# A change to a kernel

A Trainium2 kernel in raw Bass. Each change is traced through the code before it is run; then its result is given, and at the end why.

## The kernel

This version passes the check below. Parts that the changes do not touch are left out, as marked.

~~~python
import concourse.bass as bass
from concourse import mybir
from contextlib import ExitStack
def xattn_lora_moe_kernel(
    nc: bass.Bass,
    x_in: bass.AP,
    xT_in: bass.AP,
    ctx_in: bass.AP,
    ctxT_in: bass.AP,
    wT_in: bass.AP,
    bT_in: bass.AP,
    out: bass.AP,
):
    f32 = mybir.dt.float32
    f32r = mybir.dt.float32r
    u8 = mybir.dt.uint8
    u32 = mybir.dt.uint32
    ALU = mybir.AluOpType
    ACT = mybir.ActivationFunctionType
    AX = mybir.AxisListType
    P = 128
    NT, _, D = x_in.shape
    NB, _, _, M = ctxT_in.shape
    ER, O = bT_in.shape
    WC = wT_in.shape[2]
    LR = WC - O
    E = LR - ER
    R = ER // E
    C = D // P
    HC = C // 2
    H = 512
    TPB = NT // NB
    CW = ctx_in.shape[2]
    T2 = 2 * P
    XS = 8
    XF = 4
    XA = 5
    Q = 4
    QP = P // Q
    DQ = D // Q
    EQ = E // Q
    TS = 2
    QS = Q // TS
    EPS = 1e-5
    SCALING = 2.0
    SCALE = float(D) ** -0.5
    MASKED = 1e30
    assert D == 2 * H and O == 2 * H and M * 2 == P and ER == P and TPB % XS == 0
    SIDE = WC // 6 * 2
    W0 = O - 2 * SIDE
    GROUPS = [(0, W0 + LR), (W0 + LR, SIDE), (W0 + LR + SIDE, SIDE)]
    OUTS = [(0, W0), (W0, SIDE), (W0 + SIDE, SIDE)]
    G = len(GROUPS)
    WPARTS = 4
    CP = C // WPARTS
    LAST = (NB - 1, TPB - 1)
    def count(tile, per, more=0):
        b, j = tile
        return b * (TPB * per) + (j * per + more)
    def after(tile, n):
        return (tile[0], tile[1] + n)
    def exists(tile):
        return not isinstance(tile[0], int) or tile[0] * TPB + tile[1] < NT
    def turned_on_pe(tile, n):
        return isinstance(tile[0], int) and tile[0] * TPB + tile[1] < n
    def slot(tile):
        return tile[1] % XS
    def pairs(tile, per, more=0):
        b, j = tile
        return b * (TPB // 2 * per) + (j // 2 * per + more)
    stack = ExitStack()
    with stack:
        def sb(name, shape, dt=f32):
            return stack.enter_context(nc.sbuf_tensor(name, shape, dt))
        def ps(name, shape):
            return stack.enter_context(nc.psum_tensor(name, shape, f32))
        def sem(name):
            return stack.enter_context(nc.semaphore(name))
        w_hi = sb("w_hi", [P, C, WC], f32r)
        w_lo = sb("w_lo", [P, C, WC], f32r)
        b_hi = sb("b_hi", [P, O], f32r)
        b_lo = sb("b_lo", [P, O], f32r)
        w_raw = [sb(f"w_raw{i}", [P, C, GROUPS[0][1]]) for i in range(2)]
        b_raw = w_raw[1][:, 0:3, :].rearrange("p c n -> p (c n)")[:, 0:O]
        ctxT = sb("ctxT", [P, C, 2 * M], f32r)
        ctx_hi = sb("ctx_hi", [P, D], f32r)
        ctx_lo = sb("ctx_lo", [P, D], f32r)
        ctx_raw = sb("ctx_raw", [P, CW])
        mask_raw = ctx_raw[:, D:CW].bitcast(u8)
        ctxT_raw = sb("ctxT_raw", [P, C, M])
        ctxT_centred = sb("ctxT_centred", [P, C, M])
        ctx_sum = sb("ctx_sum", [P, M])
        mask_f = sb("mask_f", [P, M])
        mask_bias = sb("mask_bias", [P, M])
        any_valid = sb("any_valid", [P, 1])
        x_first = sb("x_first", [P, XF, D])
        xn = sb("xn", [P, D])
        xq = sb("xq", [P, Q, DQ])
        xT_raw = sb("xT_raw", [P, 2, 2, C, P])
        xT_parts = sb("xT_parts", [P, 2, 2, C, P], f32r)
        xT_hi = xT_parts[:, 0]
        xT_lo = xT_parts[:, 1]
        sT = sb("sT", [P, T2])
        x2T = sb("x2T", [P, C, P])
        xT2_hi = sb("xT2_hi", [P, 2, C, P], f32r)
        xT2_lo = sb("xT2_lo", [P, 2, C, P], f32r)
        ident = sb("ident", [P, P])
        one_dth = sb("one_dth", [P, P])
        iota8 = sb("iota8", [P, E])
        neg_half = sb("neg_half", [P, 1])
        eps_sum = sb("eps_sum", [P, 1])
# ... lines 112 to 157 left out
        def x(tile):
            i = slot(tile) - XF
            if i < 0:
                return x_first[:, slot(tile), :]
            return x_rest[i][:, :, :].rearrange("p c n -> p (c n)")[:, x_from[i]:x_from[i] + D]
        def base_bank(tile, g):
            return base_ps[g][tile[1] % len(base_ps[g])]
        def lr_ps(tile):
            return base_bank(tile, 0)[:, W0:W0 + LR]
        def first_x2T(tile, i):
            if tile == (0, 0):
                return base_bank(tile, 1 + i)[:, :]
            return base_bank(tile, 0)[:, :] if i == 0 else h_ps[:, :]
        def first_e(i):
            return e_split[:, :].rearrange("p (r j) -> p j r", j=Q)[:, 2 * i:2 * i + 2, :]
        def by_blocks(t):
            return t.rearrange("p (j r) -> p j r", r=QP)
        def half(t, i):
            return t[:, i * H:(i + 1) * H]
        def chunks(t, i):
            return t[:, i * HC:(i + 1) * HC, :].rearrange("p c n -> p (c n)")
        def w_columns(t, g):
            c0, n = GROUPS[g]
            return t[:, :, c0:c0 + n]
        def w_part(t, g, r):
            return w_columns(t, g)[:, r * CP:(r + 1) * CP, :]
        def raw_part(g, r):
            return w_raw[g % 2][:, r * CP:(r + 1) * CP, 0:GROUPS[g][1]]
# ... lines 186 to 188 left out
        ctxT_loaded = sem("ctxT_loaded")
        ctxT_rest_loaded = sem("ctxT_rest_loaded")
        xT_rest_loaded = [sem(f"xT_rest_loaded{i}") for i in range(2)]
        x_rest_loaded = [sem(f"x_rest_loaded{i}") for i in range(2)]
        ctx_loaded = sem("ctx_loaded")
        ctx_rest_loaded = sem("ctx_rest_loaded")
        first_ctx_half = sem("first_ctx_half")
        first_xT_half = sem("first_xT_half")
        w_loaded = [[sem(f"w_loaded{g}_{r}") for r in range(WPARTS)] for g in range(G)]
        b_loaded = sem("b_loaded")
        CONSTANTS = E + 4
        constants_ready = sem("constants_ready")
        ident_zeroed = sem("ident_zeroed")
        waits_alone = sem("waits_alone")
        tables_loaded = sem("tables_loaded")
        w_hi_done = [sem(f"w_hi_done{g}") for g in range(G)]
        w_split = [[sem(f"w_split{g}_{r}") for r in range(WPARTS)] for g in range(G)]
        b_hi_done = sem("b_hi_done")
        b_split = sem("b_split")
        ctx_sum_done = sem("ctx_sum_done")
        ctx_mean_done = sem("ctx_mean_done")
        ctx_centred = sem("ctx_centred")
        ctxT_hi_done = sem("ctxT_hi_done")
        ctxT_split = sem("ctxT_split")
        ctx_hi_done = sem("ctx_hi_done")
        ctx_split = sem("ctx_split")
        mask_step = sem("mask_step")
        ln1_step = sem("ln1_step")
        var_eps1_done = sem("var_eps1_done")
        rstd1_done = sem("rstd1_done")
        xT_hi_done = sem("xT_hi_done")
        xT_split = sem("xT_split")
        first_sT_done = sem("first_sT_done")
        first_sT_copied = sem("first_sT_copied")
        first_ln1_step = sem("first_ln1_step")
        first_xn_half = sem("first_xn_half")
        sT_done = sem("sT_done")
        sT_copied = sem("sT_copied")
        scores_done = sem("scores_done")
        softmax_step = sem("softmax_step")
# ... lines 229 to 259 left out
        FREE = 2 * G
        out_done = sem("out_done")
        block = stack.enter_context(nc.Block())
        def w_low(engine, g, r):
            engine.wait_ge(w_hi_done[g], r + 1)
            engine.tensor_tensor(w_part(w_lo, g, r), raw_part(g, r), w_part(w_hi, g, r).bitcast(f32),
                                 ALU.subtract).then_inc(w_split[g][r], 1)
        def first_ctx_low(engine, i, done):
            engine.wait_ge(ctx_hi_done, 1)
            engine.tensor_tensor(half(ctx_lo, i), half(ctx_raw, i), half(ctx_hi, i).bitcast(f32),
                                 ALU.subtract).then_inc(done, 1)
        def ctx_low(engine, b):
            engine.wait_ge(ctx_hi_done, b + 1)
            engine.tensor_tensor(ctx_lo[:, :], ctx_raw[:, 0:D], ctx_hi[:, :].bitcast(f32),
                                 ALU.subtract).then_inc(ctx_split, 1)
        @block.sync
        def _(sp):
            def load_x(tile):
                b, j = tile
                sp.dma_start(x(tile), x_in[b * TPB + j]).then_inc(x_loaded[slot(tile)], 16)
            def load_xT(tile):
                b, j = tile
                k = j // 2 % 2
                for i in range(2):
                    sp.dma_start(xT_raw[:, k, i], xT_in[b * TPB + (j + i)]).then_inc(xT_loaded[k][i], 16)
            def load_ctx(b):
                sp.dma_start(ctx_raw[:, :], ctx_in[b]).then_inc(ctx_loaded, 16)
            def load_w(g, r):
                sp.dma_start(raw_part(g, r), w_part(wT_in, g, r)).then_inc(w_loaded[g][r], 16)
            def load_ctxT(b):
                sp.dma_start(ctxT_raw[:, :, :], ctxT_in[b]).then_inc(ctxT_loaded, 16)
            def store(tile):
                b, j = tile
                sp.wait_ge(out_done, count(tile, G, FREE + G))
                sp.dma_start(out[b * TPB + j], x(tile)).then_inc(stored[slot(tile)], 16)
            def exchange(tile):
                sp.wait_ge(xn_done, count(tile, 1, 1))
                for a in range(Q):
                    sp.dma_start(xq[a * QP:(a + 1) * QP, :, :],
                                 xn[:, a * DQ:(a + 1) * DQ]).then_inc(xq_loaded, 16)
            sp.dma_start(ctxT_raw[:, 0:HC, :], ctxT_in[0][:, 0:HC, :]).then_inc(ctxT_loaded, 16)
            sp.dma_start(xT_raw[:, 0, 0, 0:HC, :], xT_in[0][:, 0:HC, :]).then_inc(xT_loaded[0][0], 16)
            sp.dma_start(x((0, 0))[:, 0:H], x_in[0][:, 0:H]).then_inc(x_loaded[0], 16)
            sp.dma_start(ctx_raw[:, 0:H], ctx_in[0][:, 0:H]).then_inc(ctx_loaded, 16)
            sp.dma_start(xT_raw[:, 0, 1, 0:HC, :], xT_in[1][:, 0:HC, :]).then_inc(xT_loaded[0][1], 16)
            sp.dma_start(x((0, 1))[:, 0:H], x_in[1][:, 0:H]).then_inc(x_loaded[1], 16)
# ... lines 306 to 321 left out
            def h_exchange(tile):
                sp.wait_ge(hq_done, count(tile, 1, 1 - 2))
                for i in range(Q):
                    sp.dma_start(h[:, i * QP:(i + 1) * QP], hq[i * QP:(i + 1) * QP, :]).then_inc(h_loaded, 16)
            def e_exchange(tile):
                sp.wait_ge(eq_done, count(tile, 1, 1 - 5))
                for i in range(Q):
                    sp.dma_start(e_raw[:, i * QP:(i + 1) * QP], eq[i * QP:(i + 1) * QP, :]).then_inc(e_loaded, 16)
            def s_exchange(tile):
                sp.wait_ge(sq_done, pairs(tile, 1, 1 - 3))
                for i in range(Q):
                    sp.dma_start(s_raw[:, i].rearrange("p k c -> p (k c)"),
                                 sq[i * QP:(i + 1) * QP, :]).then_inc(s_loaded, 16)
            def step(tile, first=False):
                b, j = tile
                if exists(after(tile, 2)) and not first:
                    exchange(after(tile, 2))
                if exists(after(tile, 3)) and not first and not turned_on_pe(after(tile, 3), 5):
                    e_exchange(after(tile, 3))
                store(tile)
                if exists(after(tile, 1)) and not first:
                    h_exchange(after(tile, 1))
                if exists(after(tile, XA)):
                    bx, jx = after(tile, XA)
                    if not isinstance(b, int) or b > 0 or jx >= XS:
                        sp.wait_ge(stored[jx % XS], b * (16 * TPB // XS) + 16 * (jx // XS))
                    elif jx == XF + 1:
                        sp.wait_ge(b_split, 1)
                    load_x(after(tile, XA))
                if first:
                    sp.wait_ge(xT_split, pairs((0, 2), 2, 2))
                    load_xT((0, 6))
                if j % 2 == 0 and exists(after(tile, 4)) and not first:
                    s_exchange(after(tile, 4))
                if j % 2 == 1 and exists(after(tile, 7)):
                    sp.wait_ge(xT_split, pairs(after(tile, 3), 2, 2))
                    load_xT(after(tile, 7))
                if j == 1 and exists((b, TPB)):
                    sp.wait_ge(ctx_split, b + 1)
                    sp.wait_ge(mask_step, b * 3 + 3)
                    load_ctx(b + 1)
                    sp.wait_ge(ctx_centred, b + 1)
                    load_ctxT(b + 1)
            for j in range(TPB):
                step((0, j), first=(j == 0))
            with sp.Fori(1, NB - 1) as b:
                for j in range(TPB):
                    step((b, j))
            for j in range(TPB - 1):
                step((NB - 1, j))
            for g in range(G):
                o0, n = OUTS[g]
                sp.wait_ge(out_done, count(LAST, G, FREE + g + 1))
                sp.dma_start(out[NT - 1][:, o0:o0 + n], x(LAST)[:, o0:o0 + n]).then_inc(stored[slot(LAST)], 16)
            for s in range(XS):
                sp.wait_ge(stored[s], 16 * NT // XS + (16 * (G - 1) if s == slot(LAST) else 0))
        @block.gpsimd
        def _(pool):
            pool.memset(one_dth[:, :], 1.0 / D).then_inc(constants_ready, 1)
            pool.memset(ident[:, :], 0.0).then_inc(ident_zeroed, 1)
            pool.wait_ge(ident_zeroed, 1)
            pool.affine_select(out=ident[:, :], in_=ident[:, :], compare_op=ALU.not_equal, fill=1.0,
                               base=0, pattern=[[-1, P]], channel_multiplier=1).then_inc(constants_ready, 1)
            pool.memset(neg_half[:, :], -0.5).then_inc(constants_ready, 1)
            pool.memset(eps_sum[:, :], EPS * D).then_inc(constants_ready, 1)
            for e in range(E):
                pool.memset(iota8[:, e:e + 1], float(e)).then_inc(constants_ready, 1)
            pool.wait_ge(constants_ready, CONSTANTS)
            def norm1(tile):
                pool.wait_ge(ln1_step, count(tile, 2, 2))
                pool.tensor_tensor(var_eps1[:, :], sum_sq1[:, :], eps_sum[:, :], ALU.add).then_inc(var_eps1_done, 1)
                pool.wait_ge(var_eps1_done, count(tile, 1, 1))
                pool.tensor_tensor(rstd1[:, :], var_eps1[:, :], neg_half[:, :], ALU.pow).then_inc(rstd1_done, 1)
            def norm2(tile):
                pool.wait_ge(ln2_step, count(tile, 4, 4))
                pool.tensor_tensor(rstd2[:, :], var_eps2[:, :], neg_half[:, :], ALU.pow).then_inc(rstd2_done, 1)
                pool.wait_ge(neg_mean2_done, count(tile, 1, 1))
                pool.wait_ge(rstd2_done, count(tile, 1, 1))
                pool.tensor_tensor(shift2[:, :], neg_mean2[:, :], rstd2[:, :], ALU.mult).then_inc(shift2_done, 1)
            def step(tile):
                if exists(after(tile, 3)):
                    norm1(after(tile, 3))
                if exists(after(tile, 2)):
                    norm2(after(tile, 2))
            norm1((0, 0))
            first_ctx_low(pool, 0, first_ctx_half)
            pool.wait_ge(xT_split, 2)
            w_low(pool, 0, 0)
            norm2((0, 0))
            norm1((0, 1))
            pool.wait_ge(x2T_hi_done, 1)
            w_low(pool, 0, 3)
            pool.wait_ge(w_split[1][3], 1)
            w_low(pool, 1, 2)
            norm2((0, 1))
            pool.wait_ge(h_done, 1)
            w_low(pool, 2, 0)
            norm1((0, 2))
            norm1((0, 3))
            norm2((0, 2))
            norm1((0, 4))
            norm2((0, 3))
            for j in range(2, TPB):
                step((0, j))
            with pool.Fori(1, NB - 1) as b:
                for j in range(TPB):
                    step((b, j))
            for j in range(TPB):
                step((NB - 1, j))
        @block.scalar
        def _(act):
            def ctxT_high(b):
                act.wait_ge(ctx_centred, b + 1)
                act.copy(ctxT[:, :, 0:M], ctxT_centred[:, :, :]).then_inc(ctxT_hi_done, 1)
            def ctx_high(b):
                act.wait_ge(ctx_loaded, b * 16 + 16)
                if isinstance(b, int) and b == 0:
                    act.wait_ge(ctx_rest_loaded, 16)
                act.wait_ge(readout_done, count((b, 0), 2))
                act.copy(ctx_hi[:, :], ctx_raw[:, 0:D]).then_inc(ctx_hi_done, 1)
            def norm1_mean(tile):
                b, j = tile
                xs = x(tile)
                junk = x2T[:, :, :].rearrange("p c n -> p (c n)")
                act.wait_ge(x_loaded[slot(tile)], b * (16 * TPB // XS) + 16 * (j // XS + 1))
                if isinstance(b, int) and tile == (0, 0):
                    act.wait_ge(x_rest_loaded[0], 16)
                act.wait_ge(rstd1_done, count(tile, 1))
                if not isinstance(b, int) or b > 0 or j > 1:
                    act.wait_ge(x2T_split, count(tile, 2, -4))
                act.activation(junk, xs, ACT.Identity, scale=-1.0 / D, accum_out=neg_mean1[:, :]).then_inc(ln1_step, 1)
            def norm1_squares(tile):
                xs = x(tile)
                junk = x2T[:, :, :].rearrange("p c n -> p (c n)")
                act.wait_ge(ln1_step, count(tile, 2, 1))
                act.activation(junk, xs, ACT.Square, bias=neg_mean1[:, :], accum_out=sum_sq1[:, :]).then_inc(ln1_step, 1)
            def xT_high(tile, i):
# ... lines 459 to 463 left out
                act.wait_ge(sT_done, pairs(tile, 1))
                act.copy(xT_hi[:, i], xT_raw[:, k, i]).then_inc(xT_hi_done, 1)
            def sT_copy(tile):
                act.wait_ge(sT_done, pairs(tile, 1, 1))
                act.wait_ge(scores_done, count(tile, 1))
                act.copy(sT[:, :], s_ps[:, 0:T2]).then_inc(sT_copied, 1)
            def softmax_exp(tile):
                act.wait_ge(softmax_step, count(tile, 5, 3))
# ... lines 472 to 478 left out
            def eT_copy(tile):
                act.wait_ge(e_loaded, count(tile, 16 * Q, 16 * Q * (1 - 5)))
                act.wait_ge(readout_done, count(tile, 2))
                act.copy(eT[:, :], e_raw).then_inc(eT_copied, 1)
            def first_softmax_exp(tile):
                act.wait_ge(softmax_step, count(tile, 5, 3))
# ... lines 485 to 490 left out
            def first_eT_copy(tile):
                act.wait_ge(eT_done, count(tile, 1, 1))
                act.wait_ge(readout_done, count(tile, 2))
                act.copy(eT[:, :], et_ps).then_inc(eT_copied, 1)
            def norm2(tile):
                act.wait_ge(shift2_done, count(tile, 1, 1))
                act.wait_ge(x2T_done, count(tile, TS))
                act.activation(xn[:, :], x(tile), ACT.Identity, bias=shift2[:, :],
                               scale=rstd2[:, :]).then_inc(xn_done, 1)
            def x2T_high(tile):
                act.wait_ge(x2T_done, count(tile, TS, TS))
                for i in range(2):
                    act.copy(chunks(xT2_hi[:, tile[1] % 2], i), chunks(x2T, i)).then_inc(x2T_hi_done, 1)
            def gate_exp(tile):
                act.wait_ge(router_step, count(tile, 7, 1))
                act.activation(gate_num[:, :], top8[:, 0:1], ACT.Exp, bias=top8[:, 1:2],
                               scale=-1.0).then_inc(gate_exp_done, 1)
            def hT_high(tile):
                act.wait_ge(h_loaded, count(tile, 16 * Q, 16 * Q * (1 - 2)))
                act.wait_ge(base_done, count(tile, G))
                act.copy(hT_hi[:, :], h[:, :]).then_inc(hT_hi_done, 1)
            def first_hT_high(tile):
                act.wait_ge(hT_done, count(tile, 1, 1))
                act.copy(hT_hi[:, :], h_ps[:, 0:P]).then_inc(hT_hi_done, 1)
            def first_sT_copy():
                act.wait_ge(first_sT_done, 1)
                act.copy(sT[:, 0:P], s_ps[:, 0:P]).then_inc(first_sT_copied, 1)
            def second_sT_copy():
                act.wait_ge(sT_done, 1)
                act.copy(sT[:, P:T2], s_ps[:, P:T2]).then_inc(sT_copied, 1)
            def first_norm2(tile):
                act.wait_ge(shift2_done, count(tile, 1, 1))
                act.wait_ge(x2T_done, count(tile, TS))
                for i, done in enumerate([first_xn_half, xn_done]):
                    act.activation(half(xn, i).rearrange("p (c a n) -> p a c n", a=Q, n=QP),
                                   x(tile).rearrange("p (a c n) -> p a c n", a=Q, n=QP)[:, :, i * HC:(i + 1) * HC],
                                   ACT.Identity, bias=shift2[:, :], scale=rstd2[:, :]).then_inc(done, 1)
            def first_x2T_high(tile):
                for i in range(2):
                    act.wait_ge(x2T_done, count(tile, TS, i + 1))
                    act.copy(chunks(xT2_hi[:, tile[1] % 2], i), first_x2T(tile, i)).then_inc(x2T_hi_done, 1)
            def b_high():
                act.wait_ge(b_loaded, 16)
                act.copy(b_hi[:, :], b_raw).then_inc(b_hi_done, 1)
            def w_high(g, r):
                act.wait_ge(w_loaded[g][r], 16)
                act.copy(w_part(w_hi, g, r), raw_part(g, r)).then_inc(w_hi_done[g], 1)
            def step(tile):
                b, j = tile
                nxt, nxt2 = after(tile, 1), after(tile, 2)
                if turned_on_pe(nxt2, 5):
                    first_softmax_exp(nxt2)
                elif exists(nxt2):
                    softmax_exp(nxt2)
                if exists(after(tile, 3)):
                    norm1_mean(after(tile, 3))
                    norm1_squares(after(tile, 3))
                gate_exp(tile)
                if j == TPB - 4 and exists((b, TPB)):
                    ctxT_high(b + 1)
                if turned_on_pe(nxt2, 5):
                    first_eT_copy(nxt2)
                elif exists(nxt2):
                    eT_copy(nxt2)
                if exists(nxt):
                    x2T_high(nxt)
                hT_high(tile)
                if j == TPB - 3 and exists((b, TPB)):
                    ctx_high(b + 1)
                if j % 2 == 1 and exists(after(tile, 5)):
                    for i in range(2):
                        xT_high(after(tile, 5), i)
                if exists(nxt2):
                    norm2(nxt2)
            act.dma_start(ctxT_raw[:, HC:C, :], ctxT_in[0][:, HC:C, :]).then_inc(ctxT_rest_loaded, 16)
            act.dma_start(xT_raw[:, 0, 0, HC:C, :], xT_in[0][:, HC:C, :]).then_inc(xT_rest_loaded[0], 16)
            act.dma_start(x((0, 0))[:, H:D], x_in[0][:, H:D]).then_inc(x_rest_loaded[0], 16)
            act.dma_start(ctx_raw[:, H:CW], ctx_in[0][:, H:CW]).then_inc(ctx_rest_loaded, 16)
            act.dma_start(xT_raw[:, 0, 1, HC:C, :], xT_in[1][:, HC:C, :]).then_inc(xT_rest_loaded[1], 16)
            act.dma_start(x((0, 1))[:, H:D], x_in[1][:, H:D]).then_inc(x_rest_loaded[1], 16)
            act.wait_ge(constants_ready, CONSTANTS)
            act.copy(gate_num[:, :], neg_half[:, :]).then_inc(tables_loaded, 1)
            xT_high((0, 0), 0)
            ctxT_high(0)
# ... lines 575 to 626 left out
                step((0, j))
            with act.Fori(1, NB - 1) as b:
                for j in range(TPB):
                    step((b, j))
            for j in range(TPB):
                step((NB - 1, j))
        @block.vector
        def _(dve):
            def mask(b):
                if b == 0:
                    dve.wait_ge(ctx_rest_loaded, 16)
                else:
                    dve.wait_ge(ctx_loaded, b * 16 + 16)
                dve.tensor_copy(mask_f[:, :], mask_raw).then_inc(mask_step, 1)
                dve.wait_ge(mask_step, b * 3 + 1)
                dve.tensor_scalar(mask_bias[:, :], mask_f[:, :], -1.0, MASKED, ALU.add, ALU.mult)\
                   .then_inc(mask_step, 1)
                dve.reduce_max(any_valid[:, :], mask_f[:, :], AX.X).then_inc(mask_step, 1)
            def ctx_sum_chunks(b):
                dve.wait_ge(ctxT_loaded, b * 16 + 16)
                if b == 0:
                    dve.wait_ge(ctxT_rest_loaded, 16)
                dve.tensor_reduce(out=ctx_sum[:, :], in_=ctxT_raw[:, :, :].rearrange("p c m -> p m c"), axis=AX.X,
                                  op=ALU.add).then_inc(ctx_sum_done, 1)
            def ctx_centre(b):
                dve.wait_ge(ctx_mean_done, b + 1)
                dve.tensor_tensor(ctxT_centred[:, :, :], ctxT_raw[:, :, :],
                                  h_ps[:, P:P + M].unsqueeze(1).to_broadcast([P, C, M]),
                                  ALU.subtract).then_inc(ctx_centred, 1)
            def ctxT_low(b):
                dve.wait_ge(ctxT_hi_done, b + 1)
                dve.tensor_tensor(ctxT[:, :, M:2 * M], ctxT_centred[:, :, :], ctxT[:, :, 0:M].bitcast(f32),
                                  ALU.subtract).then_inc(ctxT_split, 1)
            def first_norm1_stats():
                for i, loaded in enumerate([x_loaded[1], x_rest_loaded[1]]):
                    dve.wait_ge(loaded, 16)
                    dve.bn_stats(first_stats1[:, 6 * i:6 * i + 6], half(x((0, 1)), i)).then_inc(first_ln1_step, 1)
                dve.wait_ge(first_ln1_step, 2)
                dve.sem_inc(waits_alone, 1)
                dve.bn_aggr(first_mean_var1[:, :], first_stats1[:, :]).then_inc(first_ln1_step, 1)
                dve.wait_ge(first_ln1_step, 3)
                dve.wait_ge(var_eps1_done, 1)
                dve.tensor_scalar(sum_sq1[:, :], first_mean_var1[:, 1:2], float(D), None, ALU.mult).then_inc(ln1_step, 2)
            def first_x2T_low(tile):
                for i in range(2):
                    dve.wait_ge(x2T_hi_done, count(tile, 2, i + 1))
                    dve.tensor_tensor(chunks(xT2_lo[:, tile[1] % 2], i), first_x2T(tile, i),
                                      chunks(xT2_hi[:, tile[1] % 2], i).bitcast(f32), ALU.subtract).then_inc(x2T_split, 1)
            def b_low():
                dve.wait_ge(b_hi_done, 1)
                dve.tensor_tensor(b_lo[:, :], b_raw, b_hi[:, :].bitcast(f32), ALU.subtract).then_inc(b_split, 1)
            def xT_low(tile, i):
                dve.wait_ge(xT_hi_done, pairs(tile, 2, i + 1))
                dve.tensor_tensor(xT_lo[:, i], xT_raw[:, tile[1] // 2 % 2, i], xT_hi[:, i].bitcast(f32),
                                  ALU.subtract).then_inc(xT_split, 1)
            def first_xT_low(t, i):
                if t == 0:
                    dve.wait_ge(xT_hi_done, 1)
                else:
                    dve.wait_ge(xT_hi_done, 2)
                dve.tensor_tensor(chunks(xT_lo[:, t], i), chunks(xT_raw[:, 0, t], i),
                                  chunks(xT_hi[:, t], i).bitcast(f32), ALU.subtract)\
                   .then_inc(first_xT_half if i == 0 else xT_split, 1)
# ... lines 690 to 706 left out
            def first_softmax_scores(tile):
# ... lines 708 to 711 left out
                dve.scalar_tensor_tensor(out=s_part[:, :], in0=st_ps[:, M:2 * M], scalar=rstd1[:, :],
                                         in1=mask_bias[:, :], op0=ALU.mult, op1=ALU.add).then_inc(softmax_step, 1)
                dve.wait_ge(softmax_step, count(tile, 5, 1))
                dve.scalar_tensor_tensor(out=s_all[:, :], in0=st_ps[:, 0:M], scalar=rstd1[:, :],
                                         in1=s_part[:, :], op0=ALU.mult, op1=ALU.add).then_inc(softmax_step, 1)
                dve.wait_ge(softmax_step, count(tile, 5, 2))
                dve.tensor_reduce(out=neg_max[:, :], in_=s_all[:, :], axis=AX.X, op=ALU.max,
                                  negate=True).then_inc(softmax_step, 1)
            def softmax_split(tile):
                dve.wait_ge(exp_done, count(tile, 2, 2))
                dve.tensor_tensor(e_split[:, M:2 * M], e_all[:, :], e_split[:, 0:M].bitcast(f32),
                                  ALU.subtract).then_inc(e_split_done, 1)
                softmax_sum(tile)
            def e_transposes(tile):
                dve.wait_ge(e_split_done, count(tile, 1, 1))
                dve.transpose(eq, e_split[:, :].bitcast(f32)).then_inc(eq_done, 1)
            def s_transposes(tile):
                dve.wait_ge(sT_done, pairs(tile, 1, 1))
                dve.tensor_reduce(out=s_sum, in_=s_ps[:, :].rearrange("p (l t) -> p t l", l=2), axis=AX.X,
                                  op=ALU.add).then_inc(s_sum_done, 1)
                dve.wait_ge(s_sum_done, pairs(tile, 1, 1 - 3))
                dve.transpose(sq.rearrange("p (j k c) -> p k j c", k=2, c=QP),
                              s_sum.rearrange("p (k j c) -> p k j c", k=2, c=QP)).then_inc(sq_done, 1)
            def first_softmax_split(tile):
                dve.wait_ge(exp_done, count(tile, 2, 2))
                dve.tensor_tensor(first_e(1), by_blocks(e_all[:, :]), first_e(0).bitcast(f32),
                                  ALU.subtract).then_inc(e_split_done, 1)
                softmax_sum(tile)
            def softmax_sum(tile):
                dve.reciprocal(e_inv[:, :], e_sum[:, :]).then_inc(softmax_step, 1)
                dve.wait_ge(softmax_step, count(tile, 5, 4))
                dve.tensor_tensor(e_scale[:, :], e_inv[:, :], any_valid[:, :], ALU.mult).then_inc(softmax_step, 1)
            def add_readout(tile):
                dve.wait_ge(softmax_step, count(tile, 5, 5))
                for i in range(2):
                    xh = half(x(tile), i)
                    dve.wait_ge(readout_done, count(tile, 2, i + 1))
                    dve.scalar_tensor_tensor(out=xh, in0=half(ro_ps, i), scalar=e_scale[:, :], in1=xh,
                                             op0=ALU.mult, op1=ALU.add).then_inc(x1_done, 1)
            def norm2_stats(tile):
                dve.wait_ge(x1_done, count(tile, 2, 2))
                for i in range(2):
                    dve.bn_stats(stats2[:, 6 * i:6 * i + 6], half(x(tile), i)).then_inc(ln2_step, 1)
            def norm2_moments(tile):
                dve.wait_ge(ln2_step, count(tile, 4, 2))
                dve.sem_inc(waits_alone, 1)
                dve.bn_aggr(mean_var2[:, :], stats2[:, :]).then_inc(ln2_step, 1)
                dve.wait_ge(ln2_step, count(tile, 4, 3))
                dve.tensor_scalar(var_eps2[:, :], mean_var2[:, 1:2], EPS, None, ALU.add).then_inc(ln2_step, 1)
                dve.tensor_scalar(neg_mean2[:, :], mean_var2[:, 0:1], -1.0, None, ALU.mult).then_inc(neg_mean2_done, 1)
            def x2_transposes(tile, i):
                dve.wait_ge(xq_loaded, count(tile, 16 * Q, -16 * Q * 2))
# ... lines 764 to 766 left out
                dve.transpose(out_[:, i * QS:(i + 1) * QS],
                              xq[:, i * QS:(i + 1) * QS, :].rearrange("p g (c n) -> p g c n", n=QP)).then_inc(x2T_done, 1)
            def x2T_low(tile):
                k = tile[1] % 2
                for i in range(2):
                    dve.wait_ge(x2T_hi_done, count(tile, 2, i + 1))
                    dve.tensor_tensor(chunks(xT2_lo[:, k], i), chunks(x2T, i), chunks(xT2_hi[:, k], i).bitcast(f32),
                                      ALU.subtract).then_inc(x2T_split, 1)
            def router_top(tile):
                logits = lr_ps(tile)[:, ER:LR]
# ... lines 777 to 784 left out
            def router_gate(tile, turned=False):
# ... lines 786 to 793 left out
                dve.scalar_tensor_tensor(out=w_dense[:, :], in0=iota8[:, :], scalar=top2_at[:, 0:1], in1=gate_b[:, :],
                                         op0=ALU.is_equal, op1=ALU.add).then_inc(router_step, 1)
                dve.wait_ge(router_step, count(tile, 7, 7))
                if turned:
                    for i in range(EQ):
                        dve.scalar_tensor_tensor(out=h[:, :].rearrange("p (i r j) -> p i j r", i=EQ, r=R)[:, i],
# ... lines 800 to 802 left out
                                                 .to_broadcast([P, Q, R]),
                                                 op0=ALU.mult, op1=ALU.mult).then_inc(h_half if i == 0 else h_done, 1)
                    return
                dve.scalar_tensor_tensor(out=h[:, :].rearrange("p (e r) -> p e r", r=R),
                                         in0=lr_ps(tile)[:, 0:ER].rearrange("p (e r) -> p e r", r=R),
                                         scalar=gate_inv[:, :],
                                         in1=w_dense[:, :].unsqueeze(2).to_broadcast([P, E, R]),
                                         op0=ALU.mult, op1=ALU.mult).then_inc(h_done, 1)
            def hT_low(tile):
                dve.wait_ge(hT_hi_done, count(tile, 1, 1))
                dve.tensor_tensor(hT_lo[:, :], h[:, :], hT_hi[:, :].bitcast(f32),
                                  ALU.subtract).then_inc(hT_split, 1)
            def first_hT_low(tile):
                dve.wait_ge(hT_hi_done, count(tile, 1, 1))
                dve.tensor_tensor(hT_lo[:, :], h_ps[:, 0:P], hT_hi[:, :].bitcast(f32),
                                  ALU.subtract).then_inc(hT_split, 1)
            def h_transposes(tile):
                dve.wait_ge(h_done, count(tile, 1, 1))
                dve.transpose(hq, h[:, :]).then_inc(hq_done, 1)
            def add_base(tile, g):
                o0, n = OUTS[g]
                xg = x(tile)[:, o0:o0 + n]
                dve.wait_ge(base_done, count(tile, G, g + 1))
                dve.tensor_tensor(xg, base_bank(tile, g)[:, 0:n], xg, ALU.add).then_inc(out_done, 1)
            def step(tile):
                b, j = tile
                nxt, nxt2 = after(tile, 1), after(tile, 2)
                if turned_on_pe(nxt2, 5):
                    first_softmax_split(nxt2)
                elif exists(nxt2):
                    softmax_split(nxt2)
                    e_transposes(nxt2)
                if j % 2 == 0 and exists(after(tile, 4)):
                    xT_low(after(tile, 4), 0)
                if j % 2 == 1 and exists(after(tile, 3)):
                    xT_low(after(tile, 3), 1)
                if j == TPB - 2 and exists((b, TPB)):
                    ctx_low(dve, b + 1)
                router_top(tile)
                router_gate(tile)
                h_transposes(tile)
                if j == TPB - 4 and exists((b, TPB)):
                    ctx_centre(b + 1)
                if j == TPB - 3 and exists((b, TPB)):
                    mask(b + 1)
                if exists(nxt):
                    for i in range(TS):
                        x2_transposes(nxt, i)
                if j % 2 == 1 and exists(after(tile, 3)):
                    s_transposes(after(tile, 3))
                if exists(nxt2):
                    add_readout(nxt2)
                    norm2_stats(nxt2)
                hT_low(tile)
                if exists(nxt2):
                    norm2_moments(nxt2)
                if exists(nxt):
                    x2T_low(nxt)
                if j == TPB - 5 and exists((b, TPB)):
                    ctx_sum_chunks(b + 1)
                if j == TPB - 4 and exists((b, TPB)):
                    ctxT_low(b + 1)
                if turned_on_pe(after(tile, 3), 6):
                    first_softmax_scores(after(tile, 3))
                elif exists(after(tile, 3)):
                    softmax_scores(after(tile, 3))
            def add_bases(tile):
                for g in range(G):
                    add_base(tile, g)
            dve.sem_inc(out_done, FREE)
            dve.wait_ge(constants_ready, CONSTANTS)
            ctx_sum_chunks(0)
            ctx_centre(0)
            first_xT_low(0, 0)
            ctxT_low(0)
            first_xT_low(0, 1)
            mask(0)
            first_softmax_scores((0, 0))
            first_xT_low(1, 0)
            first_softmax_split((0, 0))
            first_ctx_low(dve, 1, ctx_split)
            first_xT_low(1, 1)
            add_readout((0, 0))
            norm2_stats((0, 0))
            norm2_moments((0, 0))
            first_norm1_stats()
            w_low(dve, 0, 1)
            first_x2T_low((0, 0))
            first_softmax_scores((0, 1))
            w_low(dve, 0, 2)
            first_softmax_split((0, 1))
# ... lines 894 to 922 left out
            first_x2T_low((0, 2))
            xT_low((0, 4), 1)
            first_hT_low((0, 1))
            add_readout((0, 3))
            norm2_stats((0, 3))
            norm2_moments((0, 3))
            first_softmax_scores((0, 4))
            add_bases((0, 1))
            for b in range(NB):
                for j in range(2 if b == 0 else 0, TPB):
                    step((b, j))
                    add_bases((b, j))
        @block.tensor
        def _(pe):
            def three(out_, a_hi, a_lo, w_h, w_l, start, stop, again=False):
                pe.matmul(out_, a_hi, w_h, start=start, stop=False, skip_group_check=again)
                pe.matmul(out_, a_hi, w_l, start=False, stop=False, skip_group_check=again)
                return pe.matmul(out_, a_lo, w_h, start=False, stop=stop, skip_group_check=again)
            def ctx_mean(b):
                pe.wait_ge(ctx_sum_done, b + 1)
                pe.matmul(h_ps[:, P:P + M], one_dth[:, :], ctx_sum[:, :], start=True, stop=True).then_inc(ctx_mean_done, 1)
            def first_scores(i):
                pe.wait_ge(first_xT_half, i + 1)
                cols = s_ps[:, i * P:(i + 1) * P]
                for c in range(C):
                    if c == HC:
                        pe.wait_ge(xT_split, i + 1)
                    pe.matmul(cols, ctxT[:, c, :], xT_hi[:, i, c, :], start=(c == 0), stop=False)
                    mm = pe.matmul(cols, ctxT[:, c, :], xT_lo[:, i, c, :], start=False, stop=(c == C - 1))
                mm.then_inc(first_sT_done if i == 0 else sT_done, 1)
            def pair_scores(tile):
                b, j = tile
                if j % TPB == 0:
                    pe.wait_ge(ctxT_split, b + j // TPB + 1)
                pe.wait_ge(xT_split, pairs(tile, 2, 2))
                for c in range(C):
                    mm = pe.matmul(s_ps[:, 0:2 * T2], ctxT[:, c, :], xT_parts[:, :, :, c, :], start=(c == 0), stop=(c == C - 1))
                mm.then_inc(sT_done, 1)
            def first_pair_scores(tile):
                pe.wait_ge(xT_split, pairs(tile, 2, 2))
                for c in range(C):
                    pe.matmul(s_ps[:, 0:T2], ctxT[:, c, :], xT_hi[:, :, c, :], start=(c == 0), stop=False)
                    mm = pe.matmul(s_ps[:, 0:T2], ctxT[:, c, :], xT_lo[:, :, c, :], start=False, stop=(c == C - 1))
                mm.then_inc(sT_done, 1)
# ... lines 967 to 973 left out
            def warm(n):
                for _ in range(n):
                    pe.matmul(base_bank((0, 1), 0)[:, 0:P], one_dth[:, :], one_dth[:, :], start=True, stop=True)
            def scores(tile):
                k = tile[1] % 2
                pe.wait_ge(sT_copied, pairs(tile, 1, 1))
                pe.wait_ge(x1_done, count(tile, 2))
                pe.transpose(st_ps, sT[:, k * P:(k + 1) * P], ident[:, :]).then_inc(scores_done, 1)
            def e_transpose(tile):
                pe.wait_ge(e_split_done, count(tile, 1, 1))
                pe.transpose(et_ps, e_split[:, :].bitcast(f32), ident[:, :]).then_inc(eT_done, 1)
# ... lines 985 to 996 left out
            def base(tile, g, chunks_):
                k = tile[1] % 2
                ps_ = base_bank(tile, g)[:, 0:GROUPS[g][1]]
                if chunks_[0] == 0:
                    pe.wait_ge(out_done, count(tile, G, FREE - len(base_ps[g]) * G + g + 1))
                for c in chunks_:
                    if g == 0 and c % HC == 0:
                        pe.wait_ge(x2T_split, count(tile, 2, c // HC + 1))
                    mm = three(ps_, xT2_hi[:, k, c, :], xT2_lo[:, k, c, :], w_columns(w_hi, g)[:, c, :],
                               w_columns(w_lo, g)[:, c, :], c == 0, g == 0 and c == C - 1)
                if g == 0 and c == C - 1:
                    mm.then_inc(lr_done, 1)
# ... lines 1009 to 1022 left out
                                   stop=(g == 0 and product == 2 and c == C - 1))
                if g == 0 and product == 2 and c == C - 1:
                    mm.then_inc(lr_done, 1)
            def h_transpose(tile):
                pe.wait_ge(h_half, count(tile, 1, 1))
                pe.wait_ge(h_done, count(tile, 1, 1))
                pe.transpose(h_ps[:, 0:P], h[:, :], ident[:, :]).then_inc(hT_done, 1)
            def lora_second(tile, g):
                o0, n = OUTS[g]
                if isinstance(tile[0], int) and tile == (0, 0):
                    pe.wait_ge(b_split, 1)
                pe.wait_ge(hT_split, count(tile, 1, 1))
                three(base_bank(tile, g)[:, 0:n], hT_hi[:, :], hT_lo[:, :], b_hi[:, o0:o0 + n], b_lo[:, o0:o0 + n],
                      False, True, again=(g == 0)).then_inc(base_done, 1)
            def step(tile):
                b, j = tile
                nxt2 = after(tile, 2)
                base(tile, 0, range(C))
                if j == TPB - 4 and exists((b, TPB)):
                    ctx_mean(b + 1)
                base(tile, 1, range(HC))
                if turned_on_pe(nxt2, 5):
                    e_transpose(nxt2)
                base(tile, 1, range(HC, C))
                if j % 2 == 1 and exists(after(tile, 3)):
                    if not turned_on_pe(after(tile, 3), 7):
                        pe.wait_ge(s_sum_done, pairs(after(tile, 3), 1, -3))
                    pair_scores(after(tile, 3))
                if exists(nxt2):
                    readout(nxt2)
                base(tile, 2, range(C))
                if turned_on_pe(after(tile, 3), 6):
                    scores(after(tile, 3))
                for g in range(G):
                    lora_second(tile, g)
            pe.wait_ge(constants_ready, 1)
            warm(8)
            pe.wait_ge(constants_ready, CONSTANTS)
            ctx_mean(0)
            warm(5)
            pe.wait_ge(ctxT_split, 1)
            first_scores(0)
            pe.wait_ge(first_sT_copied, 1)
            pe.transpose(st_ps, sT[:, 0:P], ident[:, :]).then_inc(scores_done, 1)
            warm(7)
            e_transpose((0, 0))
            warm(2)
            readout((0, 0))
            first_scores(1)
            warm(1)
            scores((0, 1))
            warm(7)
            first_x2_transposes((0, 0))
            first_base(0, 0, range(C))
            first_base(0, 1, range(C))
            first_base(0, 2, range(HC))
            e_transpose((0, 1))
# ... lines 1080 to 1129 left out
def kernel(x, ctx_2048, mask_BxS2_bk0, L0_ffn_weight, L0_ffn_lora_A, L0_ffn_lora_B, L0_ffn_router_w):
# ... lines 1131 to 1134 left out
    P = 128
    def by_contraction(a):
        n, d = a.shape
        return np.ascontiguousarray(a.T.reshape(d // P, P, n).transpose(1, 0, 2))
    def by_blocks(a):
        n, d = a.shape
        return np.ascontiguousarray(a.reshape(4, n // 4, d).transpose(1, 0, 2).reshape(n, d))
    def by_fourths(a):
        n, d = a.shape
        return np.ascontiguousarray(a.reshape(n // 4, 4, d).transpose(1, 0, 2).reshape(n, d))
    def by_quadrants(a):
        n, d = a.shape
        return np.ascontiguousarray(a.T.reshape(4, d // P, P // 4, n).transpose(0, 2, 1, 3).reshape(P, d // P, n))
# ... lines 1148 to 1150 left out
    B, S, D = x.shape
    E, R, _ = lora_a.shape
    O = weight.shape[0]
    w0 = O - 2 * ((O + E * R + E) // 6 * 2)
    mask_words = np.ascontiguousarray(mask).view(np.float32)[:, None, :].repeat(P, axis=1)
    arrays = {
        "x": np.ascontiguousarray(x.reshape(B * S // P, P, D)),
        "xT": np.stack([by_contraction(rows if i < 6 else by_fourths(rows))
                        for i, rows in enumerate(x.reshape(B * S // P, P, D))]),
        "ctx": np.concatenate([np.stack([by_blocks(np.concatenate([rows, rows])) for rows in ctx]), mask_words], axis=2),
        "ctxT": np.stack([by_contraction(rows) for rows in ctx]),
        "wT": by_quadrants(np.concatenate([weight[:w0], lora_a.reshape(E * R, D), router, weight[w0:]])),
        "bT": by_blocks(lora_b.transpose(0, 2, 1).reshape(E * R, O)),
    }
    nc = bacc.Bacc("TRN2", target_bir_lowering=False, num_devices=1)
    args = [nc.dram_tensor(f"in_{n}", a.shape, mb.dt.from_np(a.dtype), kind="ExternalInput").ap()
            for n, a in arrays.items()]
    out = nc.dram_tensor("out", (B * S // P, P, O), mb.dt.float32, kind="ExternalOutput").ap()
    xattn_lora_moe_kernel(nc, *args, out)
    r = run_bass_kernel_spmd(nc, [{f"in_{n}": a for n, a in arrays.items()}], core_ids=[0])
    return r.results[0]["out"].reshape(B, S, O)
~~~

## The check

Each version is built for the chip and then run in the instruction-level simulator with its race detector on. The run must end, and the outputs must be finite and agree with the reference within bounds. A version can fail by a data race, a semaphore race, a deadlock, NaN or inf, wrong values, a read of memory that it has not written, or a refusal by the build. The simulator fills memory that was never written with NaN and refuses most reads of bytes that still belong to an earlier tile.

## Change 1, to the kernel above

~~~diff
--- before.py
+++ after.py
@@ -10,6 +10,7 @@
     wT_in: bass.AP,
     bT_in: bass.AP,
     out: bass.AP,
+    ctx_rows: bass.AP,
 ):
     f32 = mybir.dt.float32
     f32r = mybir.dt.float32r
@@ -88,8 +89,9 @@
         ctx_raw = sb("ctx_raw", [P, CW])
         mask_raw = ctx_raw[:, D:CW].bitcast(u8)
         ctxT_raw = sb("ctxT_raw", [P, C, M])
-        ctxT_centred = sb("ctxT_centred", [P, C, M])
         ctx_sum = sb("ctx_sum", [P, M])
+        row_sum = sb("row_sum", [P, 1])
+        row_sums = sb("row_sums", [P, P])
         mask_f = sb("mask_f", [P, M])
         mask_bias = sb("mask_bias", [P, M])
         any_valid = sb("any_valid", [P, 1])
@@ -207,6 +209,9 @@
         b_split = sem("b_split")
         ctx_sum_done = sem("ctx_sum_done")
         ctx_mean_done = sem("ctx_mean_done")
+        row_sum_done = sem("row_sum_done")
+        row_sum_stored = sem("row_sum_stored")
+        row_sums_loaded = sem("row_sums_loaded")
         ctx_centred = sem("ctx_centred")
         ctxT_hi_done = sem("ctxT_hi_done")
         ctxT_split = sem("ctxT_split")
@@ -353,6 +358,12 @@
                     load_xT((0, 6))
                 if j % 2 == 0 and exists(after(tile, 4)) and not first:
                     s_exchange(after(tile, 4))
+                if j == 2 and exists((b, TPB)):
+                    sp.wait_ge(row_sum_done, b + 1)
+                    sp.dma_start(ctx_rows, row_sum[:, :]).then_inc(row_sum_stored, 16)
+                    sp.wait_ge(row_sum_stored, b * 16 + 16)
+                    sp.dma_start(row_sums[:, :], ctx_rows.rearrange("q o -> o q").to_broadcast([P, P]))\
+                      .then_inc(row_sums_loaded, 16)
                 if j % 2 == 1 and exists(after(tile, 7)):
                     sp.wait_ge(xT_split, pairs(after(tile, 3), 2, 2))
                     load_xT(after(tile, 7))
@@ -360,7 +371,7 @@
                     sp.wait_ge(ctx_split, b + 1)
                     sp.wait_ge(mask_step, b * 3 + 3)
                     load_ctx(b + 1)
-                    sp.wait_ge(ctx_centred, b + 1)
+                    sp.wait_ge(ctxT_split, b + 1)
                     load_ctxT(b + 1)
             for j in range(TPB):
                 step((0, j), first=(j == 0))
@@ -431,8 +442,8 @@
         @block.scalar
         def _(act):
             def ctxT_high(b):
-                act.wait_ge(ctx_centred, b + 1)
-                act.copy(ctxT[:, :, 0:M], ctxT_centred[:, :, :]).then_inc(ctxT_hi_done, 1)
+                act.wait_ge(ctx_centred, b * 2 + 2)
+                act.copy(ctxT[:, :, 0:M], ctxT_raw[:, :, :]).then_inc(ctxT_hi_done, 1)
             def ctx_high(b):
                 act.wait_ge(ctx_loaded, b * 16 + 16)
                 if isinstance(b, int) and b == 0:
@@ -642,20 +653,30 @@
                 dve.tensor_scalar(mask_bias[:, :], mask_f[:, :], -1.0, MASKED, ALU.add, ALU.mult)\
                    .then_inc(mask_step, 1)
                 dve.reduce_max(any_valid[:, :], mask_f[:, :], AX.X).then_inc(mask_step, 1)
-            def ctx_sum_chunks(b):
-                dve.wait_ge(ctxT_loaded, b * 16 + 16)
-                if b == 0:
-                    dve.wait_ge(ctxT_rest_loaded, 16)
+            def first_ctx_sum():
+                dve.wait_ge(ctxT_loaded, 16)
+                dve.wait_ge(ctxT_rest_loaded, 16)
                 dve.tensor_reduce(out=ctx_sum[:, :], in_=ctxT_raw[:, :, :].rearrange("p c m -> p m c"), axis=AX.X,
                                   op=ALU.add).then_inc(ctx_sum_done, 1)
+            def ctx_row_sum(b):
+                dve.wait_ge(ctx_loaded, b * 16 + 16)
+                dve.tensor_reduce(out=row_sum[:, :], in_=ctx_raw[:, 0:D], axis=AX.X, op=ALU.add).then_inc(row_sum_done, 1)
             def ctx_centre(b):
-                dve.wait_ge(ctx_mean_done, b + 1)
-                dve.tensor_tensor(ctxT_centred[:, :, :], ctxT_raw[:, :, :],
+                dve.wait_ge(ctxT_loaded, b * 16 + 16)
+                dve.wait_ge(row_sums_loaded, b * 16)
+                for j in range(2):
+                    keys = ctxT_raw[:, :, j * QP:(j + 1) * QP]
+                    sums = row_sums[:, :].rearrange("p (r j) -> p j r", j=Q)[:, j]
+                    dve.scalar_tensor_tensor(out=keys, in0=sums.unsqueeze(1).to_broadcast([P, C, QP]), scalar=-1.0 / D,
+                                             in1=keys, op0=ALU.mult, op1=ALU.add).then_inc(ctx_centred, 1)
+            def first_ctx_centre():
+                dve.wait_ge(ctx_mean_done, 1)
+                dve.tensor_tensor(ctxT_raw[:, :, :], ctxT_raw[:, :, :],
                                   h_ps[:, P:P + M].unsqueeze(1).to_broadcast([P, C, M]),
-                                  ALU.subtract).then_inc(ctx_centred, 1)
+                                  ALU.subtract).then_inc(ctx_centred, 2)
             def ctxT_low(b):
                 dve.wait_ge(ctxT_hi_done, b + 1)
-                dve.tensor_tensor(ctxT[:, :, M:2 * M], ctxT_centred[:, :, :], ctxT[:, :, 0:M].bitcast(f32),
+                dve.tensor_tensor(ctxT[:, :, M:2 * M], ctxT_raw[:, :, :], ctxT[:, :, 0:M].bitcast(f32),
                                   ALU.subtract).then_inc(ctxT_split, 1)
             def first_norm1_stats():
                 for i, loaded in enumerate([x_loaded[1], x_rest_loaded[1]]):
@@ -859,7 +880,7 @@
                 if exists(nxt):
                     x2T_low(nxt)
                 if j == TPB - 5 and exists((b, TPB)):
-                    ctx_sum_chunks(b + 1)
+                    ctx_row_sum(b + 1)
                 if j == TPB - 4 and exists((b, TPB)):
                     ctxT_low(b + 1)
                 if turned_on_pe(after(tile, 3), 6):
@@ -871,8 +892,8 @@
                     add_base(tile, g)
             dve.sem_inc(out_done, FREE)
             dve.wait_ge(constants_ready, CONSTANTS)
-            ctx_sum_chunks(0)
-            ctx_centre(0)
+            first_ctx_sum()
+            first_ctx_centre()
             first_xT_low(0, 0)
             ctxT_low(0)
             first_xT_low(0, 1)
@@ -938,8 +959,8 @@
                 pe.matmul(out_, a_hi, w_h, start=start, stop=False, skip_group_check=again)
                 pe.matmul(out_, a_hi, w_l, start=False, stop=False, skip_group_check=again)
                 return pe.matmul(out_, a_lo, w_h, start=False, stop=stop, skip_group_check=again)
-            def ctx_mean(b):
-                pe.wait_ge(ctx_sum_done, b + 1)
+            def first_ctx_mean():
+                pe.wait_ge(ctx_sum_done, 1)
                 pe.matmul(h_ps[:, P:P + M], one_dth[:, :], ctx_sum[:, :], start=True, stop=True).then_inc(ctx_mean_done, 1)
             def first_scores(i):
                 pe.wait_ge(first_xT_half, i + 1)
@@ -1038,8 +1059,6 @@
                 b, j = tile
                 nxt2 = after(tile, 2)
                 base(tile, 0, range(C))
-                if j == TPB - 4 and exists((b, TPB)):
-                    ctx_mean(b + 1)
                 base(tile, 1, range(HC))
                 if turned_on_pe(nxt2, 5):
                     e_transpose(nxt2)
@@ -1058,7 +1077,7 @@
             pe.wait_ge(constants_ready, 1)
             warm(8)
             pe.wait_ge(constants_ready, CONSTANTS)
-            ctx_mean(0)
+            first_ctx_mean()
             warm(5)
             pe.wait_ge(ctxT_split, 1)
             first_scores(0)
@@ -1166,6 +1185,7 @@
     args = [nc.dram_tensor(f"in_{n}", a.shape, mb.dt.from_np(a.dtype), kind="ExternalInput").ap()
             for n, a in arrays.items()]
     out = nc.dram_tensor("out", (B * S // P, P, O), mb.dt.float32, kind="ExternalOutput").ap()
-    xattn_lora_moe_kernel(nc, *args, out)
+    rows = nc.dram_tensor("ctx_rows", (P, 1), mb.dt.float32, kind="Internal").ap()
+    xattn_lora_moe_kernel(nc, *args, out, rows)
     r = run_bass_kernel_spmd(nc, [{f"in_{n}": a for n, a in arrays.items()}], core_ids=[0])
     return r.results[0]["out"].reshape(B, S, O)
~~~

### Trace

1. The diff, in order.
   - A DRAM argument `ctx_rows` [P,1] is added.
   - `ctxT_centred` goes; `row_sum` [P,1] and `row_sums` [P,P] come.
   - Semaphores `row_sum_done`, `row_sum_stored` and `row_sums_loaded` are new.
   - SP at `j == 2` stores `row_sum` to DRAM and loads it back broadcast.
   - `load_ctxT` waits on `ctxT_split` instead of `ctx_centred`.
   - `ctxT_high` copies from `ctxT_raw` and waits for `b * 2 + 2`.
   - DVE: `first_ctx_sum`, `ctx_row_sum`, in-place `ctx_centre` in two instructions, `first_ctx_centre` (+2), and `ctxT_low` from `ctxT_raw`.
   - DVE call sites: `ctx_row_sum(b + 1)` at `TPB - 5`, and the first calls renamed.
   - PE: `ctx_mean` survives only as `first_ctx_mean`.
   - Host: an Internal tensor `ctx_rows` is passed.

2. Space and operands. `ctxT_centred` held 8*64*4 = 2048 bytes per partition; the new tensors add 512 plus one padded word, so the total falls. The DRAM source `ctx_rows.rearrange("q o -> o q").to_broadcast([P, P])` is [1,128] repeated over 128 partitions. The Trainium skill's DMA page lets a source repeat; only a destination must name each element once. Both DMAs are issued from SP, with no cast. The new `scalar_tensor_tensor` has both tensor inputs in SBUF at partition 0, so both start in one quadrant.

3. Values. Does column m get the sum of row m? The host sends `by_blocks(np.concatenate([rows, rows]))`: partition p = 4r + j holds row 32j + r. In `row_sums`, `"p (r j) -> p j r"` with Q = 4 at `[:, j]` picks entries 4r + j, r = 0..31. For j = 0 these are rows 0..31 and for j = 1 rows 32..63, matching `keys` = columns 32j..32j+31. The result is sum * (-1/D) + key, the centred key. Each `ctx_raw[:, 0:D]` row is one full context row, so the sum is over all features.

4. Counts of the new semaphores. At b = 0, `ctx_row_sum(1)` waits for `ctx_loaded` 32 (16 from the first half, 16 from `load_ctx(1)`) and raises `row_sum_done` to 1; SP waits for 1. The store gives 16, and SP waits for 16. The load gives 16; `ctx_centre(1)` waits for 16. At b = 1 the values are 2, 32 and 32. The last trip is b = NB-2; at NB-1 `exists((b, TPB))` is false on both sides. `ctx_centred`: the first call adds 2, and ACT waits for 2; at batch 1 two increments make 4, and the wait is 4. The pair increments on one in-order engine, and 4 means both are done.

5. Reuse of the bounce buffers. Could DVE overwrite `row_sum` while the store reads it? The next `ctx_row_sum` waits for a `ctx_loaded` issued by SP at the next `j == 1`, after SP has passed `row_sum_stored`. Could the next store overwrite `ctx_rows` under the broadcast load? SP first waits for the next `row_sum_done`, which DVE raises after a `ctx_centre` that waited for `row_sums_loaded`. The same chain puts the next write of `row_sums` after both reads. The read-back follows `sp.wait_ge(row_sum_stored, ...)`, the full-count wait that the skill's DMA page requires between a write and a dependent read. All three are ordered.

6. `ctxT_raw` lives longer now. ACT reads it in `ctxT_high` and DVE in `ctxT_low`, which waits for `ctxT_hi_done`; its `ctxT_split` b+1 therefore implies both reads, and `load_ctxT(b + 1)` waits for that. `ctxT_low` reads DVE's own centred data only after ACT's copy, which waited for `ctx_centred`, so the same-engine write is covered by a semaphore.

7. The removed `ctx_mean` block took a wait with it. Formerly ACT's overwrite of `ctxT` came after `ctx_mean_done`, raised by PE in step TPB-4, behind the last `pair_scores` of the batch in step TPB-5. Does anything still hold `ctxT_high(b + 1)` behind that read? TPB-5 is odd, so DVE step TPB-5 runs `s_transposes` for tile TPB-2, which begins `dve.wait_ge(sT_done, pairs(tile, 1, 1))`. `ctx_centre` comes later on DVE, and ACT waits for it. The overwrite of either half of `ctxT` stays ordered. In the per-batch steps `h_ps[:, P:P + M]` loses the `ctx_mean` write and its reader in `ctx_centre` together.

8. Can the new SP wait block the ring? With TPB = 8, DVE does `ctx_row_sum` at the end of step 3 while SP stands at the end of its step 2. Needed by DVE up to there:
   - `softmax_split(5)`, scores made earlier.
   - `x2_transposes(4)`: `exchange(4)` was issued earlier in SP step 2.
   - `add_readout(5)`: needs `eT_copy(5)`, hence `e_exchange(5)`, SP step 2.
   - `hT_low(3)`: needs `h_exchange(3)`, SP step 2.
   - ACT's `norm1_mean(6)`: x(6) loaded in SP step 1.
   - `xT_low(6, 1)`: xT(6) from SP step 0 or the previous batch.
   - `ctx_loaded`: SP step 1.

   SP step 2 already waits for DVE step 3 through `h_exchange(3)` and `s_exchange(6)`, so no cycle arises.

9. With TPB = 16, DVE's call would be in step 11. Its earlier steps need SP's step 3 exchanges, and SP would stop in step 2 for ever. The printed assertion gives only `TPB % XS == 0`. The constant `j == 2` pairs exactly with `TPB - 5` = 3 when TPB = 8, which speaks for 8, though the input shapes are not printed.

10. Left out are parts of `softmax_scores`, `x2_transposes`, `router_top` and others; none of their printed lines names a changed buffer.

11. Weighing. Values, counts and reuse close. The riskiest access is ACT's overwrite of `ctxT` without `ctx_mean_done`, closed by the `sT_done` wait in `s_transposes`. The remaining doubt is a deadlock if TPB exceeds 8. The forecast is a pass.

Verdict before the run: it passes the check (chance of passing: 80 in 100).

### Result

The version passed the check.

## Why change 1 passed

A near version was refused by the build:

~~~text
AssertionError: scalar_tensor_tensor: in0 lowers to [[128, 128], [0, 8], [1, 2], [4, 32]], which has 3 free dimensions of more than one element; the compiler back end takes at most two besides the partition dimension (contiguous dimensions merge: slice or rearrange the operand so that they do, or issue one scalar_tensor_tensor per outer index) (the compiler back end: "ScalarTensorTensor instruction requires 2D or 3D inputs")
  line 644, in xattn_lora_moe_kernel: @block.vector
  line 955, in _: step((b, j))
  line 867, in step: ctx_centre(b + 1)
  line 667, in ctx_centre: dve.scalar_tensor_tensor(out=ctxT_raw[:, :, :].rearrange("p c (j r) -> p c j r", r=QP),
~~~

From that version to this one:

~~~diff
--- before.py
+++ after.py
@@ -443,5 +443,5 @@
         def _(act):
             def ctxT_high(b):
-                act.wait_ge(ctx_centred, b + 1)
+                act.wait_ge(ctx_centred, b * 2 + 2)
                 act.copy(ctxT[:, :, 0:M], ctxT_raw[:, :, :]).then_inc(ctxT_hi_done, 1)
             def ctx_high(b):
@@ -665,15 +665,14 @@
                 dve.wait_ge(ctxT_loaded, b * 16 + 16)
                 dve.wait_ge(row_sums_loaded, b * 16)
-                dve.scalar_tensor_tensor(out=ctxT_raw[:, :, :].rearrange("p c (j r) -> p c j r", r=QP),
-                                         in0=row_sums[:, :].rearrange("p (r j) -> p j r", j=Q)[:, 0:2].unsqueeze(1)
-                                         .to_broadcast([P, C, 2, QP]),
-                                         scalar=-1.0 / D,
-                                         in1=ctxT_raw[:, :, :].rearrange("p c (j r) -> p c j r", r=QP),
-                                         op0=ALU.mult, op1=ALU.add).then_inc(ctx_centred, 1)
+                for j in range(2):
+                    keys = ctxT_raw[:, :, j * QP:(j + 1) * QP]
+                    sums = row_sums[:, :].rearrange("p (r j) -> p j r", j=Q)[:, j]
+                    dve.scalar_tensor_tensor(out=keys, in0=sums.unsqueeze(1).to_broadcast([P, C, QP]), scalar=-1.0 / D,
+                                             in1=keys, op0=ALU.mult, op1=ALU.add).then_inc(ctx_centred, 1)
             def first_ctx_centre():
                 dve.wait_ge(ctx_mean_done, 1)
                 dve.tensor_tensor(ctxT_raw[:, :, :], ctxT_raw[:, :, :],
                                   h_ps[:, P:P + M].unsqueeze(1).to_broadcast([P, C, M]),
-                                  ALU.subtract).then_inc(ctx_centred, 1)
+                                  ALU.subtract).then_inc(ctx_centred, 2)
             def ctxT_low(b):
                 dve.wait_ge(ctxT_hi_done, b + 1)
~~~

The place that could most easily have broken is the operand shape in `ctx_centre`. The near version centred all keys in one `scalar_tensor_tensor`, whose `in0` was `row_sums` viewed as `[P, C, 2, QP]`. The message gives its lowered form: `[[128, 128], [0, 8], [1, 2], [4, 32]]`, three free dimensions that do not merge, where the back end takes at most two. That rule comes from the message.

The passing version runs `for j in range(2)`. Each `sums` is `[:, j]`, broadcast to `[P, C, QP]`, so `in0` has two free dimensions, steps 0 and 4. `keys` is a 32-column slice of 64-column rows, also two.

Splitting doubles the increments. The near version's ACT wait was `b + 1`; with two increments per batch it would let ACT copy before the second half was centred (not run). `act.wait_ge(ctx_centred, b * 2 + 2)` and the first call's increment of 2 keep the count right.

Other risks close in the code: `sp.wait_ge(row_sum_stored, b * 16 + 16)` stands between the DRAM store and the read-back, `load_ctxT` waits for `ctxT_split`, and the lost PE wait is covered by the `sT_done` wait in `s_transposes`.

On a chip. No chip run of this version is shown, and a pass in the simulator leaves that open.

The trace in hindsight. The forecast was right. Steps 3 to 7 carried the data and ordering. Step 2 did not decide the operand question: it checked only that "both tensor inputs in SBUF at partition 0", and left out the free-dimension count, the near version's fault. The byte counts of step 2 hold: 2048 bytes go, and 512 plus 4 come before any padding, of which the printed code says nothing. Step 6 is sound: `ctxT_low` waits for `ctxT_hi_done`. Step 9 argued that TPB = 16 would deadlock and left open only which TPB is run, since the input shapes are not printed; the pass shows that the tested shape does not deadlock.

To carry over. When a broadcast or permuted view feeds a `scalar_tensor_tensor`, count the free dimensions left after contiguous ones merge, and if the instruction is split to fit, recount every increment and wait on its semaphore.
